# A change to a kernel

A Trainium2 kernel in raw Bass. Each change is traced through the code before it is run; then its result is given, and at the end why.

## The inputs

From the reference program:

~~~python
kernel_name = 'mk_conv_attn_hybrid_d2_conv_nchw128_r2_8d187c'
~~~

The reference program's inputs, by name, type and shape:

~~~text
x: float32 [4, 64, 32, 32]
L0_conv_gamma: float32 [64]
L0_conv_beta: float32 [64]
L0_conv_W_in: float32 [256, 64]
L0_conv_conv_w: float32 [128, 1, 4]
L0_conv_conv_b: float32 [128]
L0_conv_W_x: float32 [36, 128]
L0_conv_W_dt: float32 [128, 4]
L0_conv_b_dt: float32 [128]
L0_conv_A_log: float32 [128, 16]
L0_conv_D_skip: float32 [128]
L0_conv_W_out: float32 [64, 128]
L0_conv_W_p: float32 [64, 64]
L0_conv_b_p: float32 [64]
L0_conv_s1: float32 [1]
L0_conv_s2: float32 [1]
L1_attn_Wq: float32 [64, 64]
L1_attn_Wk: float32 [64, 64]
L1_attn_Wv: float32 [64, 64]
L1_ffn_ffn_w1: float32 [33, 19, 64, 256]
L1_ffn_ffn_b1: float32 [33, 19, 256]
L1_ffn_ffn_w2: float32 [33, 19, 256, 64]
L1_ffn_ffn_b2: float32 [33, 19, 64]
L1_ffn_wq: float32 [33, 19, 64, 64]
L1_ffn_wk: float32 [33, 19, 64, 64]
L1_ffn_wv: float32 [33, 19, 64, 64]
L1_ffn_wo: float32 [33, 19, 64, 64]
L1_ffn_attn_mask: bool [33, 19]
L1_ffn_ffn_mask: bool [33, 19]
~~~

## The kernel

This version passes the check below. Parts that the changes do not touch are left out, as marked.

~~~python
import concourse.bass as bass
from concourse import mybir
from contextlib import ExitStack
FP32 = mybir.dt.float32
BF16 = mybir.dt.bfloat16
I32 = mybir.dt.int32
U32 = mybir.dt.uint32
U8 = mybir.dt.uint8
ALU = mybir.AluOpType
ACT = mybir.ActivationFunctionType
AX = mybir.AxisListType
B, C, L = 4, 64, 1024
# ... lines 13 to 15 left out
XW = L + 4
HALF = 512
# ... lines 18 to 30 left out
class Attention:
    GRP = T2C // 128
    def __init__(self, nc, ctx, w, causal, bufs=None):
# ... lines 34 to 41 left out
        if bufs is None:
            bufs = {"qt": sb("qt", [128, T2C]), "kt": sb("kt", [128, T2C]), "vv": sb("vv", [128, self.GRP, 2, C]),
                    "p": [[sb(f"p_{a}{r}", [128, L]) for r in range(2)] for a in range(2)],
                    "pts": [[sb(f"pts_{a}{r}", [128, L]) for r in range(2)] for a in range(2)],
                    "rs": sb("rs", [128, 2, 128]), "nm": sb("nm", [128, 4]), "mh": sb("mh", [128, 2]), "sm": sb("sm", [128, 4]), "rc": sb("rc", [128, 4]),
                    "s": [ps(f"s_{r}", [128, L]) for r in range(2)], "pt": ps("pt", [128, L]),
                    "ob": ps("ob", [128, HALF]), "rb": ps("rb", [128, HALF])}
        self.qt, self.kt, self.vv, self.p, self.pts = (bufs[name] for name in ("qt", "kt", "vv", "p", "pts"))
        self.rs, self.nm, self.mh, self.sm, self.rc = (bufs[name] for name in ("rs", "nm", "mh", "sm", "rc"))
        self.s, self.pt, self.ob, self.rb = (bufs[name] for name in ("s", "pt", "ob", "rb"))
        self.q_full, self.q_out = sem("q_full"), sem("q_out")
        if causal:
            self.k_full, self.k_out = sem("k_full"), sem("k_out")
        else:
            self.fold_full, self.fold_act, self.fold_dve = sem("fold_full"), sem("fold_act"), sem("fold_dve")
        self.v_full, self.v_act, self.v_dve = sem("v_full"), sem("v_act"), sem("v_dve")
        self.s_full, self.nm_done, self.p_done = sem("s_full"), sem("nm_done"), sem("p_done")
        self.turned, self.pts_dve, self.pts_act = sem("turned"), sem("pts_dve"), sem("pts_act")
        self.rc_done, self.o_full, self.o_out = sem("rc_done"), sem("o_full"), sem("o_out")
        self.rb_out = sem("rb_out")
    def prime(self, eng, *counts):
        for sem, count in counts:
            eng.sem_inc(sem, count)
    def prime_pe(self, pe):
        for sem, count in ((self.q_full, 4), (self.fold_full, 5), (self.v_full, 4), (self.s_full, 4 * self.GRP),
                           (self.turned, 4 * self.GRP), (self.o_full, self.GRP)):
            pe.sem_inc(sem, count)
    def prime_act(self, act):
        for sem, count in ((self.q_out, 2), (self.fold_act, 2), (self.v_act, 2), (self.p_done, 2 * self.GRP), (self.pts_act, self.GRP), (self.rb_out, self.GRP)):
            act.sem_inc(sem, count)
    def prime_dve(self, dve):
        for sem, count in ((self.fold_dve, 5), (self.v_dve, 2), (self.nm_done, 4 * self.GRP), (self.pts_dve, 3 * self.GRP),
                           (self.rc_done, self.GRP), (self.o_out, self.GRP)):
            dve.sem_inc(sem, count)
    def output(self, dve, k, g, to):
        dve.wait_ge(self.rb_out, self.GRP * k + g + 1)
        self.nc.vector.tensor_tensor(to, (self.ob, self.rb)[g % 2][:, 0:128], self.rs[:, g % 2, :], ALU.mult).then_inc(self.o_out, 1)
    def blocks(self, g):
        return g % 8 + 1 if self.causal else L // 128
    def small(self, g):
        return self.causal and 8 <= g < 8 + HALF // 128
    def turn_start(self, g, r):
        return HALF * r if self.small(g) else 0
    def ahead(self, g):
        return self.small(g) and self.small(g - 1)
    def start(self, g):
        return HALF if self.small(g) and g % 2 else 0
    def halves(self, g):
        n = 128 * self.blocks(g)
        return [(a, min(HALF, n - a)) for a in range(0, n, HALF)]
    def halves_before(self, g):
        return sum(len(self.halves(v)) for v in range(g)) if self.causal else 2 * g
    def turns_done(self, k, g, r):
        return 4 * self.GRP * k + 2 * self.halves_before(g) + r * len(self.halves(g))
    def evacs_done(self, k, g):
        return 2 * self.GRP * k + self.halves_before(g)
    def chunk_at(self, c):
        return self.pt[:, 0:HALF] if c % 2 else self.pt[:, HALF:L]
    def query_ready(self, eng, k, c):
        if c % 2:
            eng.wait_ge(self.fold_dve, 5 * k + (3 if c == 1 else 5))
        else:
            eng.wait_ge(self.q_out, 2 * k + c // 2 + 1)
    def pe_fold_scores(self, pe, k, wq, wk, wq_t, wk_t):
        ident = self.w["cst"][:, IDN:IDN + 128]
        self.nc.tensor.transpose(self.ob[:, 0:128], wq, ident).then_inc(self.fold_full, 1)
        self.nc.tensor.transpose(self.rb[:, 0:128], wk, ident).then_inc(self.fold_full, 1)
        pe.wait_ge(self.fold_act, 2 * k + 1)
        pe.wait_ge(self.fold_dve, 5 * k + 1)
        self.nc.tensor.matmul(self.pt[:, 0:128], wq_t, wk_t, start=True, stop=True).then_inc(self.fold_full, 1)
    def pe_fold_turn_v(self, pe, k, wv):
        self.nc.tensor.transpose(self.ob[:, 128:256], wv, self.w["cst"][:, IDN:IDN + 128]).then_inc(self.fold_full, 1)
    def pe_fold_values(self, pe, k, wv_t, wo):
        pe.wait_ge(self.fold_dve, 5 * k + 2)
        self.nc.tensor.matmul(self.rb[:, 128:256], wv_t, wo, start=True, stop=True).then_inc(self.fold_full, 1)
    def pe_project(self, pe, k, src, wqk, chunks):
        for c in chunks:
            if c == 0:
                pe.wait_ge(self.fold_act, 2 * k + 2)
            if c >= 2:
                self.query_ready(pe, k, c - 2)
            self.nc.tensor.matmul(self.chunk_at(c), wqk[:, :], src[:, c * HALF:(c + 1) * HALF],
                                  start=True, stop=True).then_inc(self.q_full, 1)
    def pe_project_v(self, pe, k, src, wv, quads):
        nc = self.nc
        for m in quads:
            if m == 0:
                pe.wait_ge(self.fold_dve, 5 * k + 4)
# ... lines 130 to 137 stand in the diff
        self.nc.scalar.activation(wq_t, self.ob[:, 0:128], ACT.Copy).then_inc(self.fold_act, 1)
        act.wait_ge(self.fold_full, 5 * k + 3)
        self.nc.scalar.activation(wqk, self.pt[:, 0:128], ACT.Copy, scale=SCALE).then_inc(self.fold_act, 1)
    def act_project(self, act, k, c):
        act.wait_ge(self.q_full, 4 * k + c + 1)
        self.nc.scalar.activation(self.qt[:, c * HALF:(c + 1) * HALF], self.chunk_at(c), ACT.Copy).then_inc(self.q_out, 1)
    def act_project_v(self, act, k, quads):
        for m in quads:
            act.wait_ge(self.v_full, 4 * k + m + 1)
            self.nc.scalar.activation(self.values(m), self.rb[:, :].rearrange("p (g c) -> p g c", c=C),
                                      ACT.Copy).then_inc(self.v_act, 1)
    def values(self, m):
        return self.vv[:, 4 * m:4 * m + 4, :, :].rearrange("p g r c -> p (g r) c")
    def dve_fold(self, dve, k, wk_t, wv_t, wvo):
        for step, to, at in ((2, wk_t, self.rb[:, 0:128]), (4, wv_t, self.ob[:, 128:256]), (5, wvo, self.rb[:, 128:256])):
            dve.wait_ge(self.fold_full, 5 * k + step)
            self.nc.vector.tensor_copy(to, at).then_inc(self.fold_dve, 1)
            if step == 4:
                self.dve_project(dve, k, 1)
    def dve_project(self, dve, k, c):
        dve.wait_ge(self.q_full, 4 * k + c + 1)
        self.nc.vector.tensor_copy(self.qt[:, c * HALF:(c + 1) * HALF], self.chunk_at(c)).then_inc(self.fold_dve, 1)
    def dve_project_v(self, dve, k, quads):
        for m in quads:
            dve.wait_ge(self.v_full, 4 * k + m + 1)
            self.nc.vector.tensor_copy(self.values(m), self.ob[:, :].rearrange("p (g c) -> p g c", c=C)).then_inc(self.v_dve, 1)
    def pe_scores(self, pe, k, g):
        nc, p, n = self.nc, g // 8, 128 * self.blocks(g)
        if self.causal:
            pe.wait_ge(self.q_out, g // 4 + 1)
            pe.wait_ge(self.k_out, 2 * p + (n - 1) // HALF + 1)
        else:
            self.query_ready(pe, k, g // 4)
        atleast(pe, self.p_done, 2 * (self.GRP * k + (g - 1 if self.small(g) and self.small(g - 1) else g)))
        plain, o = n - 128 if self.causal else n, self.start(g)
        for a in range(0, plain, HALF):
            m = min(HALF, plain - a)
            for r in range(2):
                rows = slice(C * r, C * r + C)
                part = nc.tensor.matmul(self.s[r][:, o + a:o + a + m], self.qt[rows, g * 128:(g + 1) * 128],
                                        self.kt[rows, p * L + a:p * L + a + m], start=True, stop=True)
                if not self.causal:
                    part.then_inc(self.s_full, 1)
        if self.causal:
            for r in range(2):
                rows = slice(C * r, C * r + C)
                nc.tensor.matmul(self.s[r][:, o + plain:o + n], self.qt[rows, g * 128:(g + 1) * 128],
                                 self.kt[rows, p * L + plain:p * L + n], start=True, stop=False, skip_group_check=True)
            for r in range(2):
                nc.tensor.matmul(self.s[r][:, o + plain:o + n], self.w["less"][:, 0, :], self.w["less"][:, 1, :],
                                 start=False, stop=True, skip_group_check=True).then_inc(self.s_full, 1)
    def pe_turn(self, pe, k, g, r):
        nc = self.nc
        pe.wait_ge(self.p_done, 2 * (self.GRP * k + g) + r + 1)
        if g == 0 and r == 0 and not self.causal:
            for c in (2, 3):
                self.query_ready(pe, k, c)
        for h, (a, m) in enumerate(self.halves(g)):
            if not self.causal:
                at = self.GRP * k + g
                if r == 0 and h == 0:
                    pe.wait_ge(self.pts_act, at)
                else:
                    pe.wait_ge(self.pts_dve, 3 * at + (h if r else 0) + r)
            if r == 0 and self.causal and not (self.small(g) and self.small(g - 1)):
                atleast(pe, self.pts_act, self.evacs_done(k, g))
            if r == 0 and self.small(g - 1):
                atleast(pe, self.pts_dve, self.evacs_done(k, g))
            if r == 1 and self.small(g):
                atleast(pe, self.pts_act, self.evacs_done(k, g))
            if r == 1 and self.causal and not self.small(g):
                pe.wait_ge(self.pts_dve, self.evacs_done(k, g) + len(self.halves(g)))
            o = self.turn_start(g, r)
            for j in range(a, a + m, 128):
                last = nc.tensor.transpose(self.pt[:, o + j:o + j + 128], self.p[g % 2][r][:, j:j + 128],
                                           self.w["cst"][:, IDN:IDN + 128])
            last.then_inc(self.turned, 1)
    def pe_values(self, pe, k, g, early=None):
        nc, p, bank = self.nc, g // 8, (self.ob, self.rb)[g % 2]
        if g == 0 and not self.causal:
            pe.wait_ge(self.v_dve, 2 * k + 2)
            pe.wait_ge(self.v_act, 2 * k + 2)
        pe.wait_ge(self.rc_done, self.GRP * k + g + 1)
        atleast(pe, self.o_out, self.GRP * k + g - 1)
        for r in range(2):
            i = 2 * (g % 2) + r
            nc.tensor.matmul(bank[C * r:C * r + C, 128:256], self.rc[:, i:i + 1].broadcast_to((128, C)),
                             self.w["cst"][:, IDN:IDN + 128], start=True, stop=True)
        if early:
            early(pe, g)
        done = self.evacs_done(k, g) + len(self.halves(g))
        pe.wait_ge(self.pts_dve, done if self.causal else 3 * (self.GRP * k + g + 1))
        pe.wait_ge(self.pts_act, done if self.causal else self.GRP * k + g + 1)
        n = self.blocks(g)
        for j in range(n):
            for r in range(2):
                last = nc.tensor.matmul(bank[C * r:C * r + C, 0:128], self.vv[:, p * 8 + j, r, :],
                                        self.pts[g % 2][r][:, j * 128:(j + 1) * 128], start=(j == 0), stop=(j == n - 1))
        last.then_inc(self.o_full, 1)
    def pe_all(self, pe, k, src, wa, turned_w, v_wait):
        for g in range(self.GRP):
            if g == 0:
                self.pe_fold_scores(pe, k, wa[0], wa[1], turned_w[0], turned_w[1])
                self.pe_project(pe, k, src, wa[0], (0,))
                v_wait(pe)
                self.pe_fold_turn_v(pe, k, wa[2])
                self.pe_project(pe, k, src, wa[0], (1,))
                self.pe_fold_values(pe, k, turned_w[2], wa[3])
                self.pe_scores(pe, k, 0)
                self.pe_project(pe, k, src, wa[0], (2, 3))
                self.pe_project_v(pe, k, src, wa[2], (0, 1))
# ... lines 249 to 254 left out
            if g == 0:
                self.pe_project_v(pe, k, src, wa[2], (2, 3))
# ... lines 257 to 266 left out
        at, i = self.GRP * k + g, 2 * (g % 2)
# ... lines 268 to 290 left out
    def dve_all(self, dve, k, wa, turned_w, finish, hand_over):
        last = self.GRP - 1
        for g in range(self.GRP):
            if g == 0:
                self.dve_fold(dve, k, turned_w[1], turned_w[2], wa[2])
            if 3 <= g < last:
# ... lines 297 to 309 left out
            if g == last:
                hand_over(dve, k, 2)
                finish(dve, k, g - 3)
        self.dve_turned_rest(dve, k, last)
        for g in range(last - 2, last + 1):
# ... lines 315 to 329 left out
    def act_inverse(self, act, k, g):
        bank = (self.ob, self.rb)[g % 2]
# ... lines 332 to 351 left out
def build_all(nc, w, inp, scr, out):
    ctx = ExitStack()
    with ctx:
# ... lines 355 to 362 left out
        NHH, NHC, NCC, NDA, NDB, LAG = 4, 3, 4, 3, 2, 3
# ... lines 364 to 385 left out
        py = ps("py", [DI, L])
# ... lines 387 to 401 left out
        def half(h):
            return slice(h * HALF, (h + 1) * HALF)
        def part(r):
            return slice(C * r, C * r + C)
# ... lines 406 to 470 left out
        bufs = {"qt": u2_all, "kt": dt_all, "vv": xs[:, vv_at:vv_at + T2C].rearrange("p (g r c) -> p g r c", g=T2C // 128, r=2),
# ... lines 472 to 474 left out
                "s": pb, "pt": py, "ob": px[0], "rb": px[1]}
        at = Attention(nc, ctx, w, True, bufs)
        mask_words = gate_all[0:1, 272:272 + 2 * MASKW].bitcast(I32)
        flags = gate_all[0:1, 600:600 + 2 * NSTEP * NOPS].rearrange("a (i n) -> a i n", i=2)
        t1, zq, o = xs[:, 0:T2C], xs[:, B * XW:B * XW + T2C], dtu[1]
# ... lines 480 to 483 left out
        map_full, za_done, t1_done, zq_done, t2_done = (
            sem("map_full"), sem("za_done"), sem("t1_done"), sem("zq_done"), sem("t2_done"))
        NCH, GRP = T2C // HALF, Attention.GRP
        IN, MIX = 0, 1
        def col(c):
            return slice(c * HALF, (c + 1) * HALF)
# ... lines 490 to 493 left out
        v_at = [px[0][:, :], px[1][:, :], bank(py, 0), bank(py, 1)]
# ... lines 495 to 515 left out
        row, top, idx = store[0:1, 900:932], store[0:1, 932:940], store[0:1, 940:948].bitcast(U32)
# ... lines 517 to 641 left out
        def pe_gate(pe, q, h):
# ... lines 643 to 646 left out
            rows = part(h)
            for t in range(2):
                at = xs_at(q) + t * HALF + 3 + h
                last = nc.tensor.matmul(px[h][part(t), :], w["wg"][rows, q % 2, rows], xs[rows, at:at + HALF], start=True, stop=True)
            last.then_inc(px_full[h], 1)
        def pe_b(pe, u):
# ... lines 653 to 658 left out
            for h in range(2):
                last = nc.tensor.matmul(pb[u % 2][:, half(h)], w["sel"][:, n, :], bc3[q % 2][:, half(h)], start=True, stop=True)
            last.then_inc(b_full, 1)
        def pe_sum(pe, u):
# ... lines 663 to 666 left out
            for r in range(2):
                if n == 0:
                    atleast(pe, y_free, 2 * (q - 1) + r + 1)
                for t in range(2):
                    last = nc.tensor.matmul(py[part(t), half(r)], ident[part(r), part(r)], hc[u % NHC][part(r), half(t)],
                                            start=(n == 0), stop=(n == NS - 1), skip_group_check=True)
                last.then_inc(hc_used, 1)
        def pe_skip(pe, q):
            if q == 0:
                pe.wait_ge(sel_done, 5)
            for r in range(2):
                for t in range(2):
                    nc.tensor.matmul(py[part(t), half(r)], w["dskd"][part(r), part(r)], u2[q % 2][part(r), half(t)],
                                     start=False, stop=False, skip_group_check=True)
        def pe_out_early(pe, b):
# ... lines 682 to 685 left out
            for s in range(2):
                for h in range(2):
                    at, rows = (s * B + b) * XW + 3 + h * HALF + h, slice(C * h, C * h + C)
                    to = part(b % 2)
                    nc.tensor.matmul(px[h][to, :], w["skip"][rows, s, to], xs[rows, at:at + HALF], start=(s == 0), stop=False, skip_group_check=True)
        def pe_out_late(pe, b):
            to = part(b % 2)
            for r in range(2):
                pe.wait_ge(y_free, 2 * (2 * b + 1) + r + 1)
                for s in range(2):
                    for t in range(2):
                        last = nc.tensor.matmul(px[t][to, :], w["wo"][part(t), part(r)], yg[s][part(t), half(r)],
                                                start=False, stop=(r == 1 and s == 1), skip_group_check=True)
                        if r == 1 and s == 1:
                            last.then_inc(px_full[t], 1)
# ... lines 701 to 706 left out
        late = [(natl[:, NP_, :], wpT), (natl[:, NO, :], w["wo"][:, :]), (natl[:, NQ, :], w["wq1"][:, :]), (natl[:, NK, :], w["wk1"][:, :]), (natl[:, NV, :], w["wv1"][:, :])]
        WDT = len(early)
        turns = early + [None] + mixed[:1] + later[1:] + mixed[1:] + later[:1]
        BY_DVE = WDT + 3
        def turn_at(n, shape=(128, 128)):
            if n >= BY_DVE:
                return pb[0][0:shape[0], (n - BY_DVE) * 128:(n - BY_DVE) * 128 + shape[1]]
            return py[0:shape[0], (n % 2) * HALF:(n % 2) * HALF + shape[1]]
        def late_at(n):
            return px[n // 3][:, n % 3 * 128:n % 3 * 128 + 128]
        def pe_turn(pe, n):
            if n == 0:
                pe.wait_ge(scaled, 4)
            if n == 2:
                pe.wait_ge(vec_in, 16 * 6)
            if n == 3:
                pe.wait_ge(act_w_in, 16 * 8)
            if n == WDT + 1:
                pe.wait_ge(mixed_done, 7)
            if n == BY_DVE:
                pe.wait_ge(zn_done, 1)
            atleast(pe, turn_out, n - 1 if n < BY_DVE else BY_DVE)
            if n == WDT:
                pe.wait_ge(turn_out, 4)
                nc.tensor.matmul(turn_at(n), nat_x, wdtT, start=True, stop=True).then_inc(turned, 1)
                return
            src, rows, to, _ = turns[n]
            if n == WDT + 2:
                pe.wait_ge(s_spread, 2)
            nc.tensor.transpose(turn_at(n, to.shape), src, cst[0:rows, IDN:IDN + rows]).then_inc(turned, 1)
        def pe_pair(pe, p):
            pe.wait_ge(aggr_done, p + 1)
            if p == 1:
                pe.wait_ge(zn_done, 2)
            nc.tensor.matmul(pg[p], cst[:, PAIR:PAIR + 128], mv[:, p, :], start=True, stop=True).then_inc(pair_done, 1)
        def pe_dev(pe, p, h):
            pe.wait_ge(z0_done, 2 * p + h + 1)
            if p == 1:
                pe.wait_ge(px_free[h], freed(2))
            nc.tensor.matmul(dev_at[p][h], cst[:, CEN:CEN + 128], z0[p][:, half(h)], start=True, stop=True).then_inc(dev_done, 1)
        def pe_var(pe, p, h):
            pe.wait_ge(sq_done, 2 * p + h + 1)
            nc.tensor.matmul(var_at[h], cst[:, MEAN:MEAN + 128], sq[p][:, half(h)], start=True, stop=True).then_inc(var_done, 1)
        def pe_again(pe, h):
            pe.wait_ge(sd_done, 2 + h + 1)
            nc.tensor.matmul(dev_at[1][h], cst[:, CEN:CEN + 128], z0[1][:, half(h)], start=True, stop=True).then_inc(dev_done, 1)
        def pe_warm(pe, times, to=pb[1]):
            for _ in range(times):
                nc.tensor.matmul(to[:, 0:HALF], idle[:, 0:128], idle, start=True, stop=True)
        def pe_late(pe):
            pe.wait_ge(late_in, 16 * 8)
            for n, (src, to) in enumerate(late):
                if n % 3 == 0:
                    pe.wait_ge(px_free[n // 3], freed(3))
                nc.tensor.transpose(late_at(n), src, cst[:, IDN:IDN + 128]).then_inc(late_turned, 1)
        def pe_wp(pe):
            pe.wait_ge(wp_out, 1)
            pe.wait_ge(late_out, len(late))
            nc.tensor.matmul(late_at(0), cst[:, CEN:CEN + 128], wpg, start=True, stop=True)
            nc.tensor.matmul(px[0][:, 128:129], wpT, w["bet"][:, :], start=True, stop=True).then_inc(wp_full, 1)
        def pe_mid_dev(pe, call, c):
            if call == IN:
                pe.wait_ge(xm_done, 2 * B * (c // 2 + 1) // 2)
                if c < 2:
                    pe.wait_ge(g_done, 2 * LAST + c + 1)
            else:
                pe.wait_ge(t1_done, c + 1)
            src = w["xm2"] if call == IN else t1
            nc.tensor.matmul(mid[c], cst[:, CEN:CEN + 128], src[:, col(c)], start=True, stop=True).then_inc(ln_dev, 1)
        def pe_mid_var(pe, call, c):
            pe.wait_ge(ln_sq, nth(call, c) + 1)
            if call == MIX and c == 3:
                pe.wait_ge(at.p_done, 2 * 4)
            nc.tensor.matmul(mid_var(call, c), cst[:, MEAN:MEAN + 128], sq_at(c), start=True, stop=True).then_inc(ln_var, 1)
        def pe_mid_map(pe, c):
            pe.wait_ge(ln_sd, nth(IN, c) + 1)
            nc.tensor.matmul(mid[c], w["wp"][:, :], w["xm2"][:, col(c)], start=True, stop=True).then_inc(map_full, 1)
        def pe_mid_again(pe, c):
            pe.wait_ge(ln_sd, nth(MIX, c) + 1)
            nc.tensor.matmul(mid[c], cst[:, CEN:CEN + 128], t1[:, col(c)], start=True, stop=True).then_inc(ln_again, 1)
        def pe_qk(pe, c):
            pe.wait_ge(zq_done, c + 1)
            if c < 2:
                pe.wait_ge(scan_done, UNITS - 1 + c)
            nc.tensor.matmul(qk[c][0], w["wq1"][:, :], zq[:, col(c)], start=True, stop=True).then_inc(at.q_full, 1)
            nc.tensor.matmul(qk[c][1], w["wk1"][:, :], zq[:, col(c)], start=True, stop=True).then_inc(at.k_full, 1)
        def pe_v(pe, m):
# ... lines 794 to 801 stand in the diff
                if n == 3:
                    pe_mid_dev(pe, IN, c)
                if n == 4:
                    pe_mid_var(pe, IN, c)
                if n == 5:
                    pe_mid_map(pe, c)
                if n == 7:
                    pe_mid_dev(pe, MIX, c)
                if n == 8:
                    pe_mid_var(pe, MIX, c)
                if n == 10:
                    pe_mid_again(pe, c)
                if n == 13:
                    pe_v(pe, c)
            if n == NS:
                pe.wait_ge(at.v_act, 2)
                pe_out_early(pe, B - 1)
        def pe_scores(pe, g):
            if g == 0:
                pe.wait_ge(at.q_out, 2)
                pe.wait_ge(at.k_out, 2)
                pe.wait_ge(mask_set, 2)
            if g == 4:
                pe.wait_ge(zq_done, 4)
            at.pe_scores(pe, 0, g)
        def pe_values(pe, g):
            if g == 0:
                pe.wait_ge(xm_done, 2 * B)
            at.pe_values(pe, 0, g, early=pe_first_token)
        def pe_first_token(pe, g):
            if g == 4:
                pe.wait_ge(t2_done, 1)
                nc.tensor.matmul(px[0][:, 256:257], cst[:, CEN:CEN + 128], t2[:, 0:1], start=True, stop=True)
            if g == 6:
                pe.wait_ge(token_done, 1)
                nc.tensor.matmul(px[0][:, 256:257], cst[:, CEN:CEN + 128], t2[:, 0:1], start=True, stop=True)
                nc.tensor.matmul(px[0][:, 257:258], cst[:, MEAN:MEAN + 128], token[:, 128:129], start=True, stop=True)
            if g == 8:
                pe.wait_ge(token_done, 4)
                nc.tensor.transpose(px[0][:, 256:384], token[:, 0:128], ident).then_inc(row_full, 1)
        def pe_last_dev(pe, c):
            pe.wait_ge(t2_done, 4 * c + 4)
            pe.wait_ge(at.p_done, 2 * GRP)
            nc.tensor.matmul(last_dev[c], cst[:, CEN:CEN + 128], t2[:, col(c)], start=True, stop=True).then_inc(ln_dev, 1)
        def pe_last_var(pe, c):
            pe.wait_ge(ln_sq, LN3 + c + 1)
            if c == 0:
                pe.wait_ge(at.pts_act, at.evacs_done(0, GRP))
                pe.wait_ge(at.pts_dve, at.evacs_done(0, GRP))
            if c == 2:
                pe.wait_ge(ln_sd, LN3 + 1)
            nc.tensor.matmul(last_var[c], cst[:, MEAN:MEAN + 128], last_sq(c), start=True, stop=True).then_inc(ln_var, 1)
        def pe_attend(pe, k, kf, e, n):
            pe.wait_ge(h_att, NCH * k)
            pe.wait_ge(h_ffn, NCH * kf - 1)
            for _ in range(24):
                nc.tensor.matmul(pb[0][:, 0:256], w["less"][:, 0, :], w["less"][:, :, :].rearrange("p a c -> p (a c)"), start=True, stop=True)
            pe.wait_ge(h_ffn, NCH * kf)
            pe.wait_ge(qk_loaded, ATT_LOADS * k + ATT_LOADS)
            ea.pe_all(pe, k, hn, wa, turned_w, lambda eng: eng.wait_ge(vo_loaded, ATT_LOADS * k + ATT_LOADS))
        def pe_hidden(pe, k, ka, c):
            pe.wait_ge(h_ffn, NCH * (k - 1) + NCH)
            pe.wait_ge(h_att, NCH * (ka - 1) + c + 1)
            for m, used in ((0, zh_act), (1, zh_dve)):
                for r in range(2):
                    pe.wait_ge(used, 2 * (NCH * k + c) + r - 1)
                    rows = slice(C * r, C * r + C)
                    nc.tensor.matmul(bank(pb[r], m), w1[rows, 128 * m:128 * m + 128], hn[rows, col(c)],
                                     start=True, stop=True).then_inc(z1_full, 1)
        def pe_turn_row(pe):
            nc.tensor.transpose(px[0][:, 0:128], hn[:, 0:128], ident).then_inc(row_full, 1)
        def pe_feed(pe, k, ka, e, n, b):
            pe.wait_ge(hid_loaded, HID_LOADS * k + HID_LOADS)
            pe_hidden(pe, k, ka, 0)
            for c in range(NCH):
                if c + 1 < NCH:
                    pe_hidden(pe, k, ka, c + 1)
                if c == 0:
                    pe.wait_ge(ffn_loaded, FFN_LOADS * k + FFN_LOADS)
                if c == 1:
                    pe.wait_ge(h_ffn, NCH * k + 1)
                    pe_turn_row(pe)
                pe.wait_ge(h_ffn, NCH * k + c - 1)
                if c < 2:
                    pe.wait_ge(h_att, NCH * (ka - 1) + c + 3)
                for m, made in ((0, zh_act), (1, zh_dve)):
                    pe.wait_ge(made, 2 * (NCH * k + c) + 2)
                    for r in range(2):
                        last = nc.tensor.matmul(py[C * r:C * r + C, col(c % 2)], w2[:, m, :], zh[c % 2][r][m],
                                                start=(m == 0), stop=(m == 1), skip_group_check=True)
                last.then_inc(z2_full, 1)
        def pe_select(pe, n, ka, b):
            pe.wait_ge(h_att, NCH * ka)
            pe_turn_row(pe)
        @block.tensor
        def _(pe):
            pe.wait_ge(ones_set, 3)
# ... lines 899 to 935 left out
                pe_b(pe, u + 1)
                pe_sum(pe, u - LAG)
                for h in range(2):
                    if q < LAST:
                        if n == 0:
                            pe_x(pe, q + 1, h)
                        if n == 3:
                            pe_bc(pe, q + 1, h)
                        if n == 4:
                            pe_bc_less_hi(pe, q + 1, h)
                        if n == 6:
                            pe_bc_less_mid(pe, q + 1, h)
                        if n == 7:
                            pe_dt(pe, q + 1, h)
                        if n == 9 + h:
                            pe_dt_add(pe, q + 1, h)
                    if n == 1:
                        pe_gate(pe, q, h)
                    if q % 2 == 0 and q > 0:
                        if n == 13 and h == 0:
                            pe_out_early(pe, q // 2 - 1)
                        if n == 14 and h == 0:
                            pe_out_late(pe, q // 2 - 1)
                    if n == 5 and h == 0:
                        pe_skip(pe, q)
                if u == NS + 13:
                    pe_late(pe)
                if u == NS + 15:
                    pe_wp(pe)
                if q == 0:
                    for h in range(2):
                        if n == 13:
                            pe_dev(pe, 1, h)
                        if n == 14:
                            pe_var(pe, 1, h)
                        if n == 15:
                            pe_again(pe, h)
                if q == LAST:
                    pe_first_pair(pe, n)
            pe_qk(pe, 0)
            pe_first_pair(pe, NS)
            pe_sum(pe, UNITS - 3)
            pe_qk(pe, 1)
            pe_sum(pe, UNITS - 2)
            pe_scores(pe, 0)
            pe_sum(pe, UNITS - 1)
            pe_out_late(pe, B - 1)
            at.pe_turn(pe, 0, 0, 0)
            pe_scores(pe, 1)
            at.pe_turn(pe, 0, 0, 1)
            for c in (2, 3):
                pe_mid_dev(pe, IN, c)
            at.pe_turn(pe, 0, 1, 0)
            pe_scores(pe, 2)
            at.pe_turn(pe, 0, 1, 1)
            for c in (2, 3):
                pe_mid_var(pe, IN, c)
            pe_values(pe, 0)
            at.pe_turn(pe, 0, 2, 0)
            for c in (2, 3):
                pe_mid_map(pe, c)
            pe_scores(pe, 3)
            at.pe_turn(pe, 0, 2, 1)
            pe_values(pe, 1)
            for c in (2, 3):
                pe_mid_dev(pe, MIX, c)
            at.pe_turn(pe, 0, 3, 0)
            for c in (2, 3):
                pe_mid_var(pe, MIX, c)
            at.pe_turn(pe, 0, 3, 1)
            pe_values(pe, 2)
            pe_scores(pe, 4)
            at.pe_turn(pe, 0, 4, 0)
            for g in range(5, 8):
                pe_scores(pe, g)
                at.pe_turn(pe, 0, g - 1, 1)
                pe_values(pe, g - 2)
                pe.wait_ge(at.pts_act, at.evacs_done(0, g))
                if g < 7:
                    pe_qk(pe, g - 3)
                    pe.wait_ge(at.q_out, g - 2)
                    pe.wait_ge(at.k_out, g - 2)
                else:
                    for m in (2, 3):
                        pe_v(pe, m)
                    pe.wait_ge(at.v_act, 3)
                    pe.wait_ge(at.v_dve, 1)
                at.pe_turn(pe, 0, g, 0)
            for g in range(8, GRP):
                if not at.ahead(g):
                    pe_scores(pe, g)
                if not at.small(g - 1):
                    at.pe_turn(pe, 0, g - 1, 1)
                pe_values(pe, g - 2)
                if at.ahead(g + 1):
                    pe_scores(pe, g + 1)
                at.pe_turn(pe, 0, g, 0)
                if at.small(g):
                    at.pe_turn(pe, 0, g, 1)
            at.pe_turn(pe, 0, GRP - 1, 1)
            for c in range(3):
                pe_last_dev(pe, c)
            pe_values(pe, GRP - 2)
            for c in range(2):
                pe_last_var(pe, c)
            pe_values(pe, GRP - 1)
            pe_last_var(pe, 2)
            pe_last_dev(pe, 3)
            state = ready(pe)
            pe_last_var(pe, 3)
            pe.wait_ge(h_att, 3)
            run(pe, state, pe_attend, pe_feed, pe_select)
        def act_x(act, s, h):
            act.wait_ge(px_full[h], full(s, X))
            if s >= 2:
                act.wait_ge(hc_used, 2 * (NS * (s - 2) + SKIP_AT) + 2)
                act.wait_ge(dtu_done, 2 * (s - 2) + h + 1)
            nc.scalar.activation(u2[s % 2][:, half(h)], px[h][:, :], ACT.Silu, bias=w["cb"][:, :]).then_inc(u_done, 1)
        def act_hi(act, s, h):
            act.wait_ge(px_full[h], full(s, BC))
            atleast(act, b_full, own_count(NS * (s - 1)))
            nc.scalar.activation(bc3[s % 2][:, half(h)], px[h][:, :], ACT.Copy).then_inc(hi_done, 1)
            act.wait_ge(scr_in, 16 * s)
            nc.scalar.activation(bcf[:, half(h)], px[h][0:32, :], ACT.Copy).then_inc(bcf_done, 1)
        def act_mid(act, s, h):
            act.wait_ge(px_full[h], full(s, BHI))
            nc.scalar.activation(bc3[s % 2][64:128, half(h)], px[h][64:128, :], ACT.Copy).then_inc(mid_done, 1)
        def act_lo(act, s, h):
            act.wait_ge(px_full[h], full(s, BMID))
            nc.scalar.activation(bc3[s % 2][96:128, half(h)], px[h][96:128, :], ACT.Copy).then_inc(lo_done, 1)
            act.wait_ge(lo_done, 2 * s + h + 1)
            act.sem_inc(px_free[h], 1)
        def act_dt(act, s, h):
            act.wait_ge(px_full[h], full(s, DT))
            nc.scalar.activation(ex[:, half(h)], px[h][:, :], ACT.Abs, bias=w["bdt"][:, :])
            nc.scalar.activation(rl[:, half(h)], px[h][:, :], ACT.Relu, bias=w["bdt"][:, :]).then_inc(d_read, 1)
        def act_one(act, s, h):
            act.wait_ge(d_read, 2 * s + h + 1)
            nc.scalar.activation(ex[:, half(h)], ex[:, half(h)], ACT.Exp, scale=-1.0).then_inc(e_done, 1)
            act.wait_ge(e_done, 2 * s + h + 1)
            nc.scalar.activation(px[h][:, :], ex[:, half(h)], ACT.Identity, bias=w["mone"][:, :], scale=-1.0).then_inc(one_done, 1)
        def act_ln(act, s, h):
            act.wait_ge(one_done, 2 * s + h + 1)
            nc.scalar.activation(dt[s % 2][:, half(h)], px[h][:, :], ACT.Ln, scale=-1.0).then_inc(ln_done, 1)
        def act_ln0(act, h):
            act.wait_ge(lost_done, h + 1)
            nc.scalar.activation(dt[0][:, half(h)], px[h][:, :], ACT.Ln, scale=-1.0).then_inc(ln_done, 1)
        def act_late(act, n):
            act.wait_ge(late_turned, 3 if n < 3 else len(late))
            nc.scalar.activation(late[n][1], late_at(n), ACT.Copy).then_inc(late_out, 1)
            if late[n][1] is wpT:
                act.wait_ge(late_out, n + 1)
                nc.scalar.activation(wpg, wpT, ACT.Identity, scale=w["gam"][:, :]).then_inc(wp_out, 1)
        def act_wp(act):
            act.wait_ge(wp_full, 1)
            nc.scalar.activation(w["wp"][:, :], late_at(0), ACT.Copy).then_inc(wp_out, 1)
            nc.scalar.activation(w["bp"][:, :], px[0][:, 128:129], ACT.Identity, bias=w["vcol"][:, 0, 5:6]).then_inc(wp_out, 1)
        def act_normed(act):
            act.wait_ge(x_in[1], 16)
            act.wait_ge(grs_done, 2)
            nc.scalar.activation(z0[1][:, :], w["xst"][:, L:T2C], ACT.Identity, bias=gm[:, 1:2]).then_inc(z0_moved, 1)
            act.wait_ge(z0_moved, 1)
            for h in range(2):
                nc.scalar.activation(z0[1][:, half(h)], z0[1][:, half(h)], ACT.Identity, scale=grs[:, 1:2]).then_inc(z0_done, 1)
        def act_affine(act, kind):
            act.wait_ge(zn_done, 4)
            nc.scalar.activation(aff[1][kind], zn[1][:, :], ACT.Identity, bias=w["vcol"][:, kind, 4:5],
                                 scale=w["vcol"][:, kind, 3:4]).then_inc(aff_done, 1)
# ... lines 1104 to 1154 left out
        def act_v(act, m):
            act.wait_ge(at.v_full, m + 1)
            nc.scalar.activation(at.values(m), v_at[m].rearrange("p (g c) -> p g c", c=C), ACT.Copy).then_inc(at.v_act, 1)
# ... lines 1158 to 1196 left out
        def act_weights(act, e):
            for i, name in ((1, "wk"), (3, "wo")):
                src = inp[name].rearrange("b o i j -> i (b o) j")[:, bass.ds(e, 1), :].rearrange("i a j -> i (a j)")
                for r in range(2):
                    s = slice(C * r, C * r + C)
                    act.dma_start(wa[i][s, s], src).then_inc(qk_loaded if i < 2 else vo_loaded, 16)
        def act_attend(act, k, kf, e, n):
            settle(act, ea.v_full, 4 * k, passed)
# ... lines 1205 to 1214 left out
        def _(act):
# ... lines 1216 to 1222 left out
            for r in range(2):
                act.dma_start(natl[part(r), NO, :].rearrange("p (t d) -> p t d", t=2),
                              inp["W_out"][:, part(r)].unsqueeze(1).broadcast_to((C, 2, C))).then_inc(act_w_in, 16)
# ... lines 1226 to 1440 left out
        def dve_group(dve, p):
            here = slice(p, p + 1)
# ... lines 1443 to 1465 left out
        def dve_copied(dve, to, src, ready, done):
            dve.wait_ge(*ready)
            nc.vector.tensor_copy(to, src).then_inc(done, 1)
# ... lines 1469 to 1474 left out
        def dve_zq(dve, c):
# ... lines 1476 to 1478 left out
            nc.vector.tensor_tensor(zq[:, col(c)], mid[c], sd_at(c), ALU.mult).then_inc(zq_done, 1)
# ... lines 1480 to 1482 left out
        def dve_v(dve, m):
            dve.wait_ge(at.v_full, m + 1)
            nc.vector.tensor_copy(at.values(m), v_at[m].rearrange("p (g c) -> p g c", c=C)).then_inc(at.v_dve, 1)
# ... lines 1486 to 1491 left out
        def finish(dve, g):
            here, temp = slice(g * 128, g * 128 + 128), o[:, (g % 8) * 128:(g % 8) * 128 + 128]
# ... lines 1494 to 1578 left out
        def _(dve):
# ... lines 1580 to 1589 left out
            for slot, lo, hi in ((NCA, 3, 2), (NCB, 1, 0)):
                for part, tap in ((0, lo), (1, hi)):
                    nc.vector.tensor_scalar(nat[:, slot, C * part:C * part + C], win[:, 0, :],
# ... lines 1593 to 1739 left out
        def _(pool):
# ... lines 1741 to 1746 left out
            for r in range(2):
                s = slice(C * r, C * r + C)
# ... lines 1749 to 1755 left out
            for slot, lo, hi in ((0, 3, 2), (1, 1, 0)):
                for part, tap in ((0, lo), (1, hi)):
                    nc.gpsimd.tensor_scalar(nat2[:, slot, C * part:C * part + C].rearrange("p (y x) -> p y x", y=8), shuffled(win[:, 0, :]),
# ... lines 1759 to 1778 left out
            for k in range(2):
                rows = slice(C * k, C * k + C)
                for i, at in ((0, IDN + C * k), (1, PERM)):
                    for r in range(2):
                        nc.gpsimd.tensor_scalar(w["skip"][rows, i, C * r:C * r + C], cst[rows, at:at + C],
                                                w["scol"][rows, i:i + 1], None, ALU.mult).then_inc(skip_set, 1)
# ... lines 1785 to 1800 left out
        def sp_attend(sp, k, kf, e, n):
            settle(sp, ea.v_full, 4 * k, passed)
            for i, name in ((0, "wq"), (2, "wv")):
                src = inp[name].rearrange("b o i j -> i (b o) j")[:, bass.ds(e, 1), :].rearrange("i a j -> i (a j)")
                for r in range(2):
                    s = slice(C * r, C * r + C)
                    sp.dma_start(wa[i][s, s], src).then_inc(qk_loaded if i < 2 else vo_loaded, 16)
# ... lines 1808 to 1851 left out
        def _(sp):
# ... lines 1853 to 1863 left out
            def spread(s):
                b, kind = s // 2, s % 2
                p, rows = b // 2, slice(C * (b % 2), C * (b % 2) + C)
                sp.wait_ge(aff_done, 2 * p + kind + 1)
                sp.wait_ge(pad_set, 1)
                sp.dma_start(xs[0:C, xs_at(s) + 3:xs_at(s) + 3 + L], aff[p][kind][rows, :]).then_inc(xs_in[s], 16)
                sp.dma_start(xs[C:128, xs_at(s) + 4:xs_at(s) + 4 + L], aff[p][kind][rows, :]).then_inc(xs_in[s], 16)
# ... lines 1871 to 1894 left out
INPUTS = {"x": "x", "gamma": "L0_conv_gamma", "beta": "L0_conv_beta", "W_in": "L0_conv_W_in",
# ... lines 1896 to 1900 left out
          "wq": "L1_ffn_wq", "wk": "L1_ffn_wk", "wv": "L1_ffn_wv", "wo": "L1_ffn_wo",
          "attn_mask": "L1_ffn_attn_mask", "ffn_mask": "L1_ffn_ffn_mask"}
def program(nc, inp, out):
    ctx = ExitStack()
    with ctx:
        shapes = {"cst": [128, CONSTW], "bp": [128, 1],
                  "eps": [128, 1], "mone": [128, 1], "wp": [128, 128], "wq1": [128, 128], "wk1": [128, 128], "wv1": [128, 128],
# ... lines 1908 to 1910 left out
        at = 0
# ... lines 1912 to 1919 left out
        w["sel"] = ctx.enter_context(nc.sbuf_tensor("w_sel", [128, NS, 128], BF16))
# ... lines 1921 to 1925 left out
def constants():
# ... lines 1927 to 1933 left out
    same = (r[:, None] // C == r[None, :] // C)
# ... lines 1935 to 1937 left out
    for part in (0, 64, 96):
        t[part:part + 32, SELV:SELV + 32] = np.eye(32)
    t[:, IOTA:IOTA + 72] = 4 * np.arange(72)
    return t
def kernel(**inputs):
# ... lines 1943 to 1953 left out
    for name, a in arrays.items():
        inp[name[3:]] = nc.dram_tensor(name, a.shape, mybir.dt.from_np(a.dtype), kind="ExternalInput").ap()
# ... lines 1956 to 1959 left out
~~~

## The check

Each version is built for the chip and then run in the instruction-level simulator with its race detector on. The run must end, and the outputs must be finite and agree with the reference within bounds. A version can fail by a data race, a semaphore race, a deadlock, NaN or inf, wrong values, a read of memory that it has not written, or a refusal by the build. The simulator fills memory that was never written with NaN and refuses most reads of bytes that still belong to an earlier tile.

## Change 1, to the kernel above

~~~diff
--- before.py
+++ after.py
@@ -130,8 +130,10 @@
             pe.wait_ge((self.v_dve, self.v_act)[m % 2], 2 * k + m // 2)
             for j in range(4):
                 g = 4 * m + j
-                last = nc.tensor.matmul((self.ob, self.rb)[m % 2][:, j * 128:(j + 1) * 128],
-                                        src[:, g * 128:(g + 1) * 128], wv[:, :], start=True, stop=True)
+                for r in range(2):
+                    rows = slice(C * r, C * r + C)
+                    last = nc.tensor.matmul((self.ob, self.rb)[m % 2][:, j * 128 + C * r:j * 128 + C * r + C],
+                                            src[rows, g * 128:(g + 1) * 128], wv[rows, rows], start=True, stop=True)
             last.then_inc(self.v_full, 1)
     def act_fold(self, act, k, wq_t, wqk):
         act.wait_ge(self.fold_full, 5 * k + 1)
@@ -794,8 +796,9 @@
             pe.wait_ge(zq_done, 2 * (m // 2) + 2)
             for j in range(4):
                 g = 4 * m + j
-                last = nc.tensor.matmul(v_at[m][:, j * 128:(j + 1) * 128], zq[:, g * 128:(g + 1) * 128], w["wv1"][:, :],
-                                        start=True, stop=True)
+                for r in range(2):
+                    last = nc.tensor.matmul(v_at[m][:, j * 128 + C * r:j * 128 + C * r + C], zq[part(r), g * 128:(g + 1) * 128],
+                                            w["wv1"][part(r), part(r)], start=True, stop=True)
             last.then_inc(at.v_full, 1)
         def pe_first_pair(pe, n):
             for c in range(2):
~~~

### Trace

1. Hunks.
 - Hunk 1, `pe_project_v` of `Attention`: each 128-deep matmul per `j` becomes two, `r = 0, 1`. They use `src[rows, ...]` and `wv[rows, rows]`, and write columns `j*128 + C*r` to `+C` of `ob` (even `m`) or `rb` (odd `m`). `v_full` still rises on the last one.
 - Hunk 2, `pe_v`: the same split, with `zq[part(r), ...]` and `w["wv1"][part(r), part(r)]`, into `v_at[m]` (`px[0]`, `px[1]`, the two banks of `py`). `at.v_full` still rises once per `m`.

2. Shapes. The stationary operand is `src[rows, g*128:(g+1)*128]`, [64, 128], so M = 128. The moving operand is `wv[rows, rows]`, [64, 64], so N = 64. The output is 128 partitions by 64 fp32. For r = 0 both operands start at partition 0, for r = 1 both start at partition 64. The two operands of each matmul agree in rows, so they are legal.

3. Coverage. For `j = 0`: columns 0-63, then 64-127. For `j = 3`: 384-447, then 448-511. All 512 columns of the bank are written, and the reader `rearrange("p (g c) -> p g c", c=C)` sees eight groups of 64 as before. No byte is left unwritten.

4. Are the values the same? The old product summed over all 128 rows, so equality needs zero off-diagonal blocks. `act_weights` and `sp_attend` load `wa[i][s, s]` only, which is block-diagonal in form; `wvo` is a product of such blocks. The zeroing of the rest of `wa` and the load of `natl[:, NV, :]` are in left-out lines. The printed form points to equal values, and no wrong value follows from it.

5. Does `start=True` twice in one bank destroy anything? For j = 0, r = 1 the flag clears the bits of the whole bank, not the data. Every matmul here is a single group with `stop=True`, and none accumulates later. The packed starts lose nothing.

6. Semaphores. `last.then_inc(self.v_full, 1)` is after the `j` loop, so `v_full` rises by one per `m`: 4 per `k`, matching `wait_ge(self.v_full, 4*k + m + 1)`. Does `last`, a row-64 matmul, finish after the preceding row-0 ones? The Trainium skill's TensorE page says matmuls start and complete in program order, concurrent row tiles included, so the increment covers all eight.

7. Can the r = 0 and r = 1 matmuls write one bank at the same time? For m = 0, j = 0: r = 0 occupies array rows 0-63 and writes `ob[:, 0:64]`; r = 1 occupies rows 64-127 and writes `ob[:, 64:128]`. Both cover partitions 0-127, hence all four quadrants of the same 2 KiB bank. Nothing stands between them: no wait, and the next instruction on the queue is the other row tile. The TensorE page says matmuls in distinct row groups run concurrently, starting about 4 ns apart; N = 64 takes longer than that.

8. Is that allowed when the columns are disjoint? The PSUM page says different row tiles cannot access one bank at the same time and software must keep them apart; two TensorE writes of different row tiles of one tiling mode into one bank and quadrant raise the collision error, measured from 4 fp32 columns up. Here there are 64 columns. In-order completion does not separate overlapping streams.

9. Do the other split matmuls of this kernel do the same? `pe_scores` sends row tile r to `self.s[r]`; `pe_sum` and `pe_skip` send row tile r to `half(r)` of `py`; `pe_gate` sends rows `part(h)` to `px[h]`; `pe_out_early` sends rows `C * h` to `C * h + C` to `px[h]`; `pe_out_late` sends `part(t)` to `px[t]`; `pe_hidden` sends row r to `pb[r]`. In each, one row tile has its own bank. The new code alone puts two row tiles into one bank.

10. Middle and last trips: j = 1 r = 0 follows j = 0 r = 1 in the same bank, so the pair alternates eight times. For m = 1 it happens in `rb`. `pe_v` repeats it in `px[0]`, `px[1]` and both `py` banks, and is met first, in `pe_first_pair` at n = 13.

11. Weighing. Coverage, counts and flags close. The unordered pair of row tiles in one bank is on every trip and on every schedule, first at `v_at[0]`. Expected is a PSUM bank conflict between the two matmuls, reported as a race; the remaining doubt is whether the check models row-tile overlap.

Verdict before the run: it fails with a data race (chance of passing: 12 in 100).

### Result

The version failed with a data race.

~~~text
PsumBankConflict: PSUM bank conflict (core 0): PE WRITE(px_0) and the earlier PE WRITE(px_0) both use PSUM bank 4, partitions 0-31, and nothing orders them: the earlier instruction is PE instruction #1014 and engine PE is only synchronized with PE instructions through #999. PSUM collision: two Tensor Engine matmuls from different row tiles (stationary operands at SBUF partitions 0 and 64, tiling mode 64x128) write the same PSUM bank quadrant (partitions 0-127 and 0-127) without ordering. The PE array runs different row tiles of one tiling mode concurrently; on trn2 this is NRT error 1004 (PSUM_COLLISION) at 4 or more fp32 columns per matmul and silently wrong sums at 1-2 columns.
Prior Instruction I-1546 :  PE Matmult wait:S[zq_done]>=2 out=[dt.float32@px_0_set:[[512, 128], [1, 64]]] in=[dt.float32@w_wv1_set:[[128, 64], [1, 64]], dt.float32@w_xs_set+4112:[[8224, 64], [1, 128]]] start_tensor_calc=True stop_tensor_calc=True tile_size=(64, 128) tile_position=(0, 0) 
Current Instruction I-1547 :  PE Matmult out=[dt.float32@px_0_set+64:[[512, 128], [1, 64]]] in=[dt.float32@w_wv1_set+8256:[[128, 64], [1, 64]], dt.float32@w_xs_set+530448:[[8224, 64], [1, 128]]] start_tensor_calc=True stop_tensor_calc=True tile_size=(64, 128) tile_position=(64, 0) 
~~~

## Trying a fix

Steps 7 and 8 found this fault: I-1546 and I-1547, stationary partitions 0 and 64 in mode 64x128, are `pe_v`'s r = 0 and r = 1 matmuls into `px_0`, columns 0 and 64. A repair must give each row tile its own bank, in `pe_project_v` too, with `values` matching.

~~~diff
--- before.py
+++ after.py
@@ -129,10 +129,9 @@
                 pe.wait_ge(self.fold_dve, 5 * k + 4)
             pe.wait_ge((self.v_dve, self.v_act)[m % 2], 2 * k + m // 2)
-            for j in range(4):
-                g = 4 * m + j
-                for r in range(2):
-                    rows = slice(C * r, C * r + C)
-                    last = nc.tensor.matmul((self.ob, self.rb)[m % 2][:, j * 128 + C * r:j * 128 + C * r + C],
-                                            src[rows, g * 128:(g + 1) * 128], wv[rows, rows], start=True, stop=True)
+            rows = slice(C * (m % 2), C * (m % 2) + C)
+            for j in range(8):
+                g = 8 * (m // 2) + j
+                last = nc.tensor.matmul((self.ob, self.rb)[m % 2][:, j * C:(j + 1) * C],
+                                        src[rows, g * 128:(g + 1) * 128], wv[rows, rows], start=True, stop=True)
             last.then_inc(self.v_full, 1)
     def act_fold(self, act, k, wq_t, wqk):
@@ -150,5 +149,5 @@
                                       ACT.Copy).then_inc(self.v_act, 1)
     def values(self, m):
-        return self.vv[:, 4 * m:4 * m + 4, :, :].rearrange("p g r c -> p (g r) c")
+        return self.vv[:, 8 * (m // 2):8 * (m // 2) + 8, m % 2, :]
     def dve_fold(self, dve, k, wk_t, wv_t, wvo):
         for step, to, at in ((2, wk_t, self.rb[:, 0:128]), (4, wv_t, self.ob[:, 128:256]), (5, wvo, self.rb[:, 128:256])):
@@ -795,9 +794,8 @@
         def pe_v(pe, m):
             pe.wait_ge(zq_done, 2 * (m // 2) + 2)
-            for j in range(4):
-                g = 4 * m + j
-                for r in range(2):
-                    last = nc.tensor.matmul(v_at[m][:, j * 128 + C * r:j * 128 + C * r + C], zq[part(r), g * 128:(g + 1) * 128],
-                                            w["wv1"][part(r), part(r)], start=True, stop=True)
+            for j in range(8):
+                g = 8 * (m // 2) + j
+                last = nc.tensor.matmul(v_at[m][:, j * C:(j + 1) * C], zq[part(m % 2), g * 128:(g + 1) * 128],
+                                        w["wv1"][part(m % 2), part(m % 2)], start=True, stop=True)
             last.then_inc(at.v_full, 1)
         def pe_first_pair(pe, n):
~~~

Even m now uses only row tile 0 and odd m only row tile 1, each in its own bank. Each m still fills 512 columns with eight matmuls and one increment. The wait `zq_done >= 2 * (m // 2) + 2` already covers eight blocks, and each pair of m values fills the same half of `vv` as before. The new risk is that two engines write interleaved 64-column pieces of `vv`, possibly meeting an aliasing rule in left-out lines. A pass is likely. Chance of passing: 87 in 100.

The patched version passed the check.

The run confirms, in simulation and not on a chip, that the patch cures the fault: each `m` keeps one row tile in one bank, with no added wait, and `values` follows the new layout. The 64-row split stays. What is given up is the alternation of row tiles from matmul to matmul; the tiles can now overlap only where `m` changes. No hunk was tested alone, and no other printed place needs mending. The try's sentence that a repair must give each row tile its own bank is too strict: a wait for one row tile's matmul to complete before the other row tile's matmul starts would also have ordered the two.

## Why change 1 failed

The Trainium skill's PSUM page decides the case: software must keep different row tiles out of one bank and quadrant at the same time, and disjoint columns do not help. Before the change each matmul was 128 deep, with `zq[:, ...]` and `w["wv1"][:, :]`, so only one row tile existed. A chip would be harmed: that page measures error 1004 at 4 or more fp32 columns, and these matmuls write 64.

The trace in hindsight. Steps 7 and 8 decided it and hold. The failing run also settled step 11's doubt, since the check does model row-tile overlap.

Step 10 is false in "the pair alternates eight times": per `m` there are eight matmuls, hence four r = 0/r = 1 pairs and seven changes of row tile.

Step 4 rested on left-out lines about the weights' zero blocks. The patched version keeps the same 64-row slices and passes, which settles that doubt for this check.

To carry over. When a full-depth matmul is split into partition halves, check that the two row tiles write different PSUM banks or quadrants, or are separated by a wait or an explicit drain. Disjoint columns, fresh `start=True` groups and in-order completion do not keep them apart.
